# A change to a kernel

A Trainium2 kernel in Tile for eight cores. Each change is traced through the code before it is run; then its result is given, and at the end why.

## The inputs

From the reference program:

~~~python
kernel_name = 'mk_macaron_d1_jaxref_r4_5462de'
~~~

The reference program's inputs, by name, type and shape, before any split over the cores:

~~~text
L0_attn_x: bfloat16 [2, 1024, 512]
L0_attn_Wu: bfloat16 [512, 512]
L0_attn_bu: bfloat16 [512]
L0_attn_Wv: bfloat16 [512, 512]
L0_attn_bv: bfloat16 [512]
L0_attn_Wg1: bfloat16 [128, 512]
L0_attn_bg1: bfloat16 [128]
L0_attn_Wg2: bfloat16 [512, 128]
L0_attn_bg2: bfloat16 [512]
L0_attn_conv_w: bfloat16 [512, 1, 3]
L0_attn_conv_b: bfloat16 [512]
L0_ffn_gate_weight: bfloat16 [8, 512]
L0_ffn_wi: bfloat16 [8, 512, 2048]
L0_ffn_wo: bfloat16 [8, 2048, 512]
~~~

## The kernel

This version passes the check below. Parts that the changes do not touch are left out, as marked.

~~~python
from contextlib import ExitStack
import ml_dtypes
import numpy as np
import concourse.bass as bass
import concourse.tile as tile
from concourse import mybir
DT = mybir.dt
F32, F16, BF16, I32 = DT.float32, DT.float16, DT.bfloat16, DT.int32
ALU = mybir.AluOpType
ACT = mybir.ActivationFunctionType
AX = mybir.AxisListType
ENG = mybir.EngineType
GROUPS = [list(range(8))]
ALL = ("core_a", "core_b", "hbm")
D = 512
CAP = 320
SLOTS = (128, 128, 64)
EPS = 1e-5
def input_shard_spec():
    return {
        "L0_ffn_wi": (ALL, None, None),
        "L0_ffn_wo": (ALL, None, None),
    }
def _const_f16():
    p = np.arange(128)
    neg = -(p[:, None] >= p[None, :]).astype(np.float32)
    iota = np.broadcast_to(p[None, :], (128, 128))
    return np.concatenate([np.eye(128), neg, np.ones((128, 128)), iota, np.full((128, 16), 1025.0)], 1).astype(np.float16)
def _const_f32():
    p = np.arange(128)
    c = np.arange(16)
    tok = c[None, :] * 128 + p[:, None] - 2048
    i3 = np.broadcast_to(np.array([1025, 1026, 1027])[None], (128, 3))
    i8 = np.broadcast_to(np.arange(8)[None] - 8, (128, 8))
    tk2 = np.stack([np.broadcast_to(128.0 * (c[None, :] - 16), (128, 16)), np.broadcast_to(p[:, None], (128, 16))], 2).reshape(128, 32)
    return np.concatenate([tok, i3, i8, np.zeros((128, 16)), tk2], 1).astype(np.float32)
def _const_core():
    out = np.zeros((8, 129), np.float32)
    for r in range(8):
        out[r, 0] = r - 8
        m = np.zeros((8, 12), np.float32)
        for q in range(8):
            if q // 4 != r // 4:
                continue
            m[q, 0:4] = q < r
            m[q, 4:8] = q == r + 1
            m[q, 8:12] = q == r - 1
        out[r, 1:97] = m.reshape(-1)
        cm = np.zeros((2, 16), np.float32)
        for i in range(2):
            cm[i, : 2 * r + i + 1] = 1
        out[r, 97:129] = cm.reshape(-1)
    return np.broadcast_to(out[:, None, :], (8, 128, 129)).copy()
def kernel(tc, ins, outs):
    with tc.manual_schedule(engines={ENG.PE, ENG.DVE, ENG.Activation, ENG.SP}):
        _kernel(tc, ins, outs)
def _kernel(tc, ins, outs):
    nc = tc.nc
    V, S, P, T = nc.vector, nc.scalar, nc.gpsimd, nc.tensor
# ... lines 60 to 65 left out
    def after(inst, prior, sync=False):
        cls = mybir.DependencyClass.Sync if sync else mybir.DependencyClass.NoSync
        tc.add_manual_dep(inst, prior.name, mybir.DependencyInfo(cls, mybir.DependencyReason.DATA), reason="order")
    with ExitStack() as es_:
        sb = es_.enter_context(tc.sbuf_pool(name="sb", bufs=1))
        dr = es_.enter_context(tc.tile_pool(name="dr", bufs=1, space=bass.MemoryType.DRAM))
        ph = es_.enter_context(tc.psum_pool(name="ph", bufs=3))
        po = es_.enter_context(tc.psum_pool(name="po", bufs=2))
        pt = es_.enter_context(tc.psum_pool(name="pt", bufs=2))
        pst = es_.enter_context(tc.psum_pool(name="ps", bufs=1))
        def t_(shape, dt, name):
            return sb.tile(shape, dt, name=name)
        def broadcast(name, pairs, early=300, outs=None):
            sends = []
            outs = outs or [o for o, _, _ in pairs]
            with ExitStack() as st:
                with tc.high_priority(offset=early):
                    cc = st.enter_context(tc.collective(replica_groups=GROUPS, shared_outs=outs, sems=1, stream=name))
                (r,) = cc.sems
                inc = 0
                for o, i, pat in pairs:
                    inc += cc.remote_dma_broadcast_einops(o, i, remote_sem=r, repeat=pat)
                    sends.append(list(nc.all_instructions())[-1])
                    if len(sends) > 1:
                        tc.declare_no_dep(sends[-1], sends[-2], reason="disjoint destinations")
                cc.wait_inc(r, inc, acquire=outs)
            return sends
        def load(eng, dst, src):
            return eng.dma_start(out=dst, in_=src)
        pid = nc.sync.partition_id()
        identb, gwr = t_([128, 128], BF16, "identb"), t_([8, D], BF16, "gwr")
        k16, k32, kc = t_([128, 528], F16, "k16"), t_([128, 75], F32, "k32"), t_([128, 129], F32, "kc")
        xo = t_([128, 2, D], BF16, "xo")
        wi, wo = t_([128, 4, 2048], BF16, "wi"), t_([128, 16, D], BF16, "wo")
        wur, wvr = t_([128, 4, D], BF16, "wur"), t_([128, 4, D], BF16, "wvr")
        wg1r, wg2r = t_([128, D], BF16, "wg1r"), t_([128, 4, 128], BF16, "wg2r")
# ... lines 102 to 109 left out
        def load_wi(g):
            return load(nc.sync, wi[:, :, 512 * g : 512 * g + 512], ins["L0_ffn_wi"][0, :, 512 * g : 512 * g + 512].rearrange("(k p) i -> p k i", p=128)).ins
        def load_wo(g):
            return load(nc.sync, wo[:, 4 * g : 4 * g + 4, :], ins["L0_ffn_wo"][0, 512 * g : 512 * g + 512, :].rearrange("(k p) d -> p k d", p=128)).ins
# ... lines 114 to 116 left out
        for row, nm, k in ((0, "bu", 4), (4, "bv", 4), (8, "bg1", 1), (9, "conv_b", 4)):
            load(nc.sync, vec[row : row + k, :], ins["L0_attn_" + nm][:].rearrange("(k p) -> k p", p=128))
        load(nc.sync, cw[:], ins["L0_attn_conv_w"][:, 0, :].rearrange("(k p) t -> p k t", p=128))
        load(nc.sync, cb[:], ins["L0_attn_conv_b"][:].unsqueeze(0))
        load(nc.sync, bg2[:], ins["L0_attn_bg2"][:].unsqueeze(0))
        load(nc.sync, wg1r[:], ins["L0_attn_Wg1"][:, :])
        load(nc.sync, wg2r[:], ins["L0_attn_Wg2"][:, :].rearrange("(k p) d -> p k d", p=128))
        identh, negl, onesh, iotah = (k16[:, 128 * i : 128 * i + 128] for i in range(4))
        c1025 = k16[:, 512:528]
        tokm, iota3, iota8, zer16 = k32[:, 0:16], k32[:, 16:19], k32[:, 19:27], k32[:, 27:43]
        tk2 = k32[:, 43:75].rearrange("p (c w) -> p c w", w=2)
        pidm8 = kc[:, 0:1]
        cmask = kc[:, 1:97].rearrange("p (q c) -> p q c", q=8)
        colmask = kc[:, 97:129].rearrange("p (i c) -> p i c", i=2)
        onesb = t_([128, 128], BF16, "onesb")
        V.memset(onesb[:], 1.0)
        ones1 = t_([1, 256], F16, "ones1")
        V.memset(ones1[:], 1.0)
        mhalf = t_([128, 2], F32, "mhalf")
# ... lines 136 to 141 left out
        xg = [t_([128, D], BF16, f"xg{j}") for j in range(3)]
        rg = [t_([128, D], F16, f"rg{j}") for j in range(3)]
        sg = [t_([128, 4], F32, f"sg{j}") for j in range(3)]
        for j in range(3):
            V.memset(xg[j][:], 0.0)
        def preload(func):
            S.activation(scr[:], one1[:], func)
        eb = dr.tile([3, 8, 128, D], F16, name="eb")
        nb = [dr.tile([8, 2, 128, D], F16, name="nb")][0]
        sd = dr.tile([8, 2, 128, 4], F32, name="sd")
        xb = dr.tile([8, 2, 128, D], BF16, name="xb")
        gwT = t_([128, 4, 8], BF16, "gwT")
        pg = pt.tile([128, 4, 8], BF16, name="pt_t")
# ... lines 155 to 157 left out
        pgs = pst.tile([128, 64], F32, name="ps_t")
# ... lines 159 to 163 left out
        V.tensor_tensor(glo[:], gwf[:], ghi[:], op=ALU.subtract)
        def stats(src, name):
            mv, st = t_([128, 2], F32, name + "mv"), t_([128, 6], F32, name + "st")
            rs = t_([128, 1], F32, name + "rs")
            V.bn_stats(st[:], src)
            V.bn_aggr(mv[:], st[:])
            V.tensor_scalar(rs[:], mv[:, 1:2], EPS, None, op0=ALU.add)
            pw = P.tensor_tensor(rs[:], rs[:], mhalf[:, 0:1], op=ALU.pow).ins
            return mv, rs, pw
        def gate(lg, name):
            mx, eq, e8 = t_([128, 2], F32, name + "mx"), t_([128, 2, 8], F32, name + "eq"), t_([128, 2], F32, name + "e8")
            V.tensor_reduce(mx[:], lg[:], axis=AX.X, op=ALU.max)
            for i in range(2):
                V.scalar_tensor_tensor(eq[:, i, :], lg[:, i, :], mx[:, i : i + 1], iota8, op0=ALU.is_equal, op1=ALU.mult)
            V.tensor_reduce(e8[:], eq[:], axis=AX.X, op=ALU.min)
            return mx, e8
        def top_prob(ll, mx, rs, name):
            nb_, ex, sm = t_([128, 2], F32, name + "nb"), t_([128, 2, 8], F32, name + "ex"), t_([128, 2], F32, name + "sm")
            for i in range(2):
                V.scalar_tensor_tensor(nb_[:, i : i + 1], mx[:, i : i + 1], -1.0, rs[i], op0=ALU.mult, op1=ALU.mult)
                S.activation(ex[:, i, :], ll[:, i, :], ACT.Exp, bias=nb_[:, i : i + 1], scale=rs[i], accum_out=sm[:, i : i + 1])
            return sm
        def half_inverse(sm, name):
            hp = t_([128, 2], F32, name)
            V.reciprocal(hp[:], sm[:])
            V.tensor_scalar(hp[:], hp[:], 0.5, None, op0=ALU.mult)
            return hp
        c16w = {}
        for w in (1, 6):
            c16w[w] = t_([128, 3, w], F16, f"c16w{w}")
            V.memset(c16w[w][:], 0.0)
            V.memset(c16w[w][:, :, 0:1], 16.0)
        oh = t_([128, 2, 128, 8], F16, "oh")
        ioT = t_([128, 128, 8], F16, "ioT")
        def route(eall, payload, w, dt, name):
            ea = eall[:].rearrange("p r i -> p (r i)")
            m, s = t_([128, 16], F16, name + "m"), t_([128, 16], F16, name + "s")
            pr = pst.tile([128, 64], F32, name="ps_t")
            T.matmul(pr[:, 0:16], onesh, c1025, start=True, stop=False)
            V.tensor_scalar(m[:], ea, pidm8, None, op0=ALU.is_equal)
            V.tensor_tensor_scan(s[:], m[:], zer16, 0.0, op0=ALU.add, op1=ALU.add)
            T.matmul(pr[:, 0:16], negl, m[:], start=False, stop=False)
            T.matmul(pr[:, 0:16], onesh, s[:], start=False, stop=True)
            pay = t_([128, 16, w], dt, name + "pay")
            payload(pay, m)
            hi, lo = t_([128, 16], F16, name + "hi"), t_([128, 16], F16, name + "lo")
            V.tensor_scalar(hi[:], pr[:, 0:16], 1.0 / 128, -127.0 / 256, op0=ALU.mult, op1=ALU.add)
            eq3, r3 = t_([128, 16, 3], dt, name + "eq3"), t_([128, 16, 3, w], dt, name + "r3")
            V.scalar_tensor_tensor(lo[:], hi[:], -128.0, pr[:, 0:16], op0=ALU.mult, op1=ALU.add)
            V.tensor_tensor(eq3[:], hi[:].unsqueeze(2).to_broadcast([128, 16, 3]), iota3.unsqueeze(1).to_broadcast([128, 16, 3]), op=ALU.is_equal)
            P.tensor_tensor(r3[:], eq3[:].unsqueeze(3).to_broadcast([128, 16, 3, w]), pay[:].unsqueeze(2).to_broadcast([128, 16, 3, w]), op=ALU.mult)
            pi = po.tile([128, 3, w], F32, name="po_t")
            T.matmul(pi[:].rearrange("p j w -> p (j w)"), onesh, c16w[w][:].rearrange("p j w -> p (j w)"), start=True, stop=False)
            for g in range(2):
                V.tensor_tensor(oh[:, g], ioT[:], lo[:, 8 * g : 8 * g + 8].unsqueeze(1).to_broadcast([128, 128, 8]), op=ALU.is_equal)
                for c in range(8):
                    T.matmul(pi[:].rearrange("p j w -> p (j w)"), oh[:, g, :, c], r3[:, 8 * g + c].rearrange("p j w -> p (j w)"), start=False, stop=g * 8 + c == 15)
            return pi
        def warm(n, pool=None):
            pool = pool or pst
            pw = pool.tile([128, D], F32, name=pool.name + "_t")
            for _ in range(n):
                T.matmul(pw[:], identh, k16[:, 0:512], start=True, stop=True)
        hT_all = [t_([128, 16, 128], F16, f"hT{j}") for j in range(3)]
        def ffn_all(src, name, finish, filler):
            nTs = {}
            def tr(j):
                n = SLOTS[j]
                ptt = pt.tile([128, 4, 128], F16, name="pt_t")
                for k in range(4):
                    T.transpose(ptt[:, k, 0:n], src[j][0:n, 128 * k : 128 * k + 128], identh[0:n, 0:n])
                nTs[j] = t_([128, 4, 128], F16, f"{name}nT{j}")
                V.tensor_copy(nTs[j][:, 0:2, 0:n], ptt[:, 0:2, 0:n])
                (S.copy if j == 0 else V.tensor_copy)(nTs[j][:, 2:4, 0:n], ptt[:, 2:4, 0:n])
            def up(j, gs):
                n = SLOTS[j]
                for g in gs:
                    pht = ph.tile([128, 4, 128], F32, name="ph_t")
                    for c in range(4):
                        ic = 4 * g + c
                        for k in range(4):
                            T.matmul(pht[:, c, 0:n], wi[:, k, 128 * ic : 128 * ic + 128], nTs[j][:, k, 0:n], start=k == 0, stop=k == 3)
                    S.activation(hT_all[j][:, 4 * g : 4 * g + 4, 0:n], pht[:, :, 0:n], ACT.Gelu)
            def down(j):
                n = SLOTS[j]
                pot = po.tile([128, D], F32, name="po_t")
                for ic in range(16):
                    T.matmul(pot[0:n, :], hT_all[j][:, ic, 0:n], wo[:, ic, :], start=ic == 0, stop=ic == 15)
                finish(j, n, pot)
            tr(0)
            filler()
            up(0, range(3))
            tr(1)
            up(0, [3])
            down(0)
            up(1, range(3))
            tr(2)
            up(1, [3])
            down(1)
            up(2, range(4))
            down(2)
        xT = t_([128, 4, 256], BF16, "xT")
        for i in range(2):
            ptx = pt.tile([128, 4, 128], BF16, name="pt_t")
# ... lines 268 to 276 left out
        plg = pst.tile([128, 2, 8], F32, name="ps_t")
# ... lines 278 to 282 left out
        eall0 = t_([128, 8, 2], F32, "eall0")
        broadcast("ea0", [(eall0[:], e0[:], "R p f -> S p R f")])
        sp0, sall0 = t_([128, 2, 4], BF16, "sp0"), t_([128, 8, 8], BF16, "sall0")
        V.tensor_copy(sp0[:, :, 0:2], ms0[:])
        sent0 = V.tensor_tensor(sp0[:, :, 2:4], ms0[:], sp0[:, :, 0:2], op=ALU.subtract).ins
        after(load_wi(1), sent0, sync=True)
# ... lines 289 to 294 left out
        for src, dst in ((wur, wuT),):
            for k in range(4):
                pw = pt.tile([128, 4, 128], BF16, name="pt_t")
# ... lines 298 to 302 left out
        sm0 = top_prob(lgs, mx0, [ms0[:, i, 1:2] for i in range(2)], "p0")
        Oo = t_([128, 2, 8], F16, "Oo")
        V.tensor_tensor(Oo[:], e0[:].unsqueeze(2).to_broadcast([128, 2, 8]), iota8.unsqueeze(1).to_broadcast([128, 2, 8]), op=ALU.is_equal)
        def pay0(pay, m):
            P.tensor_tensor(pay[:, :, 0:2], tk2, m[:].unsqueeze(2).to_broadcast([128, 16, 2]), op=ALU.mult)
            P.tensor_tensor(pay[:, :, 2:6], sall0[:].rearrange("p r (i w) -> p (r i) w", i=2), m[:].unsqueeze(2).to_broadcast([128, 16, 4]), op=ALU.mult)
        pi0 = route(eall0, pay0, 6, BF16, "r0")
        idx0 = t_([128, 3], I32, "idx0")
        with nc.allow_low_precision(reason="exact integers"):
            V.tensor_reduce(idx0[:], pi0[:, :, 0:2], axis=AX.X, op=ALU.add)
        ms3 = t_([128, 3, 2], F32, "ms3")
        preload(ACT.Gelu)
        V.tensor_reduce(ms3[:], pi0[:, :, 2:6].rearrange("p j (h w) -> p j w h", h=2), axis=AX.X, op=ALU.add)
        for j in range(3):
            n = SLOTS[j]
            P.indirect_dma_start(out=xg[j][0:n, :], out_offset=None, in_=x, in_offset=bass.IndirectOffsetOnAxis(ap=idx0[0:n, j : j + 1], axis=0), bounds_check=2047, oob_is_err=False)
        wg1T, wg2T = t_([128, 4, 128], BF16, "wg1T"), t_([128, 4, 128], BF16, "wg2T")
        bias = t_([128, 16], F32, "bias")
        pv = pt.tile([128, 16], BF16, name="pt_t")
        T.transpose(pv[:], vec[:], identb[0:16, 0:16])
        vecT = t_([128, 16], BF16, "vecT")
        S.copy(bias[:], pv[:])
        S.copy(vecT[:], pv[:])
        pm = po.tile([128, 5, 8], F32, name="po_t")
# ... lines 327 to 333 left out
        pw = pt.tile([128, 4, 128], BF16, name="pt_t")
# ... lines 335 to 337 left out
        pw = pt.tile([128, 4, 128], BF16, name="pt_t")
# ... lines 339 to 348 left out
        prk = pst.tile([128, 2, 8], F32, name="ps_t")
# ... lines 350 to 352 left out
        ng = [t_([128, D], F16, f"ng{j}") for j in range(3)]
        es = [t_([128, D], F16, f"es{j}") for j in range(3)]
        normed = []
        def norm_slots(j):
            n = SLOTS[j]
            normed.append(V.tensor_scalar(ng[j][0:n, :], xg[j][0:n, :], ms3[0:n, j, 0:1], ms3[0:n, j, 1:2], op0=ALU.subtract, op1=ALU.mult).ins)
        norm_slots(0)
        warm(4, ph)
        after(load_wo(0), normed[0], sync=True)
# ... lines 362 to 364 left out
        def own_slots():
            orr, ork, keep = t_([128, 2, 8], F32, "orr"), t_([128, 2], F32, "ork"), t_([128, 2], F32, "keep")
            V.tensor_tensor(orr[:], prk[:], Oo[:], op=ALU.mult)
            V.tensor_reduce(ork[:], orr[:], axis=AX.X, op=ALU.add)
            V.tensor_scalar(keep[:], ork[:], float(CAP), None, op0=ALU.is_lt)
            V.tensor_tensor(hp0[:], hp0[:], keep[:], op=ALU.mult)
            q1, q2 = t_([128, 2], F32, "q1"), t_([128, 2], F32, "q2")
            V.tensor_scalar(q1[:], ork[:], 128.0, 896.0, op0=ALU.is_ge, op1=ALU.mult)
            V.tensor_scalar(q2[:], ork[:], 256.0, 896.0, op0=ALU.is_ge, op1=ALU.mult)
            V.tensor_tensor(q1[:], q1[:], q2[:], op=ALU.add)
            V.tensor_tensor(q1[:], q1[:], ork[:], op=ALU.add)
            V.scalar_tensor_tensor(q2[:], e0[:], 128.0, q1[:], op0=ALU.mult, op1=ALU.add)
            V.scalar_tensor_tensor(q1[:], q2[:], 1024.0, keep[:], op0=ALU.add, op1=ALU.mult)
            ridx = t_([128, 2], I32, "ridx")
            V.tensor_copy(ridx[:], q1[:])
            return ridx
        identf = t_([128, 128], F32, "identf")
        cwf, dg = t_([128, 4, 3], F32, "cwf"), t_([128, 3, 4, 128], F16, "dg")
        tgh = t_([128, 3, 4, 8], F16, "tgh")
        got = {}
        def fin1(j, n, pot):
            V.tensor_copy(es[j][0:n, :], pot[0:n, :])
            broadcast(f"eb{j}", [(eb[j, :, 0:n, :], es[j][0:n, :], "R p f -> S R p f")])
        mgh = t_([128, 4, 8], F16, "mgh")
        cgh, cgl = t_([1, 2, 8], F16, "cgh"), t_([1, 2, 8], F16, "cgl")
        idx8, ss = t_([128, 8], I32, "idx8"), t_([128, 2, 4], F32, "ss")
        def fill1():
            norm_slots(1)
            norm_slots(2)
            V.memset(idx8[:], 2048)
            V.memset(ss[:], 0.0)
            V.tensor_copy(mgh[:], pm[:, 0:4, :])
            for i in range(2):
                V.tensor_copy(cgh[:, i, :], pm[0:1, 4, :])
                V.tensor_tensor(cgl[:, i, :], pm[0:1, 4, :], cgh[:, i, :], op=ALU.subtract)
            got["ridx"] = own_slots()
            V.tensor_copy(identf[:], identh)
            V.tensor_copy(cwf[:], cw[:])
            V.tensor_tensor(tgh[:], gwf[:].unsqueeze(1).to_broadcast([128, 3, 4, 8]), cwf[:].rearrange("p k a -> p a k").unsqueeze(3).to_broadcast([128, 3, 4, 8]), op=ALU.mult)
            for a in range(3):
                for k in range(4):
                    V.tensor_scalar(dg[:, a, k, :], identh, cwf[:, k, a : a + 1], None, op0=ALU.mult)
            for q in range(3):
                V.memset(rg[q][:], 0.0)
                V.memset(sg[q][:], 0.0)
        ffn_all(ng, "a", fin1, fill1)
        for src, dst in ((wvr, wvT),):
            for k in range(4):
                pw = pt.tile([128, 4, 128], BF16, name="pt_t")
                for r in range(4):
                    T.transpose(pw[:, r, :], src[:, r, 128 * k : 128 * k + 128], identb[:])
                S.copy(dst[:, k, :], pw[:].rearrange("p r c -> p (r c)"))
        preload(ACT.Sigmoid)
# ... lines 418 to 421 left out
        x1, x1p = t_([128, 2, D], F32, "x1"), [t_([128, 2, D], BF16, f"x1p{q}") for q in range(2)]
        x1T = [t_([128, 2, 4, 128], BF16, f"x1T{q}") for q in range(2)]
        n1, nT = t_([128, 2, D], F16, "n1"), t_([128, 4, 258], F16, "nT")
# ... lines 425 to 427 left out
        pot2 = [po.tile([128, D], F32, name="po_t") for i in range(2)]
        def x1_part(i, q, copy):
            T.matmul(pot2[i][:], identb[:], x1p[q][:, i, :], start=False, stop=False)
            ptf = ph.tile([128, 4, 128], BF16, name="ph_t")
            for k in range(4):
                T.transpose(ptf[:, k, :], x1p[q][:, i, 128 * k : 128 * k + 128], identb[:])
            return lambda: copy(x1T[q][:, i], ptf[:])
        def norm_part(i):
            ptn = pt.tile([128, 4, 128], F16, name="pt_t")
            for k in range(4):
                T.transpose(ptn[:, k, :], n1[:, i, 128 * k : 128 * k + 128], identh)
            S.copy(nT[:, :, 1 + 128 * i : 129 + 128 * i], ptn[:])
# ... lines 440 to 462 left out
        plg2 = pst.tile([128, 2, 8], F32, name="ps_t")
        def conv(i, a):
            for k in range(4):
                T.matmul(pot2[i][:, 128 * k : 128 * k + 128], nT[:, k, 128 * i + a : 128 * i + a + 128], dg[:, a, k, :], start=False, stop=False)
        def conv_gate(i, a):
            for k in range(4):
                T.matmul(plg2[:, i, :], nT[:, k, 128 * i + a : 128 * i + a + 128], tgh[:, a, k, :], start=False, stop=False)
        def proj(pht, w, c):
            for b in range(2):
                rc = 2 * c + b
                for k in range(4):
                    T.matmul(pht[:, b, :], w[:, k, 128 * rc : 128 * rc + 128], nTc[:, k, :], start=k == 0, stop=k == 3)
# ... lines 475 to 477 left out
        pht = ph.tile([128, 2, 256], F32, name="ph_t")
# ... lines 479 to 482 left out
        pu = [ph.tile([128, 2, 256], F32, name="ph_t")]
        proj(pu[0], wuT, 0)
        gt = t_([128, 4, 256], F32, "gt")
        for c in range(2):
            pgt = ph.tile([128, 2, 256], F32, name="ph_t")
# ... lines 488 to 493 left out
        pu.append(pt.tile([128, 2, 256], F32, name="pt_t"))
# ... lines 495 to 500 left out
        vb = t_([128, 4, 256], F32, "vb")
        for c in range(2):
            pht = pt.tile([128, 2, 256], F32, name="pt_t") if c == 0 else ph.tile([128, 2, 256], F32, name="ph_t")
# ... lines 504 to 538 left out
        for i in range(2):
            for rc in range(4):
                T.matmul(plg2[:, i, :], go[:, rc, 128 * i : 128 * i + 128], mgh[:, rc, :], start=False, stop=False)
        T.matmul(plg2f, ones1[:, 0:128], cgl[:].rearrange("p i e -> p (i e)"), start=False, stop=True)
        for rc in range(4):
            T.matmul(pot2[1][:], go[:, rc, 128:256], wuT[:, rc, :], start=False, stop=rc == 3)
        rsnd = t_([128, 2, D], F16, "rsnd")
        x2b = t_([128, 2, D], BF16, "x2b")
        ln2 = [stats(pot2[0][:], "s20")]
        mx2, e2 = gate(plg2, "g2")
        eall2 = t_([128, 8, 2], F32, "eall2")
        broadcast("ea2", [(eall2[:], e2[:], "R p f -> S p R f")])
        def rows(i):
            mv2, rs2, _ = ln2[i]
            V.tensor_scalar(rsnd[:, i, :], pot2[i][:], mv2[:, 0:1], rs2[:, 0:1], op0=ALU.subtract, op1=ALU.mult)
            S.copy(x2b[:, i, :], pot2[i][:])
        def nb_pairs():
            rows(0)
            yield nb[:, 0], rsnd[:, 0, :], "R p f -> S R p f"
            ln2.append(stats(pot2[1][:], "s21"))
            rows(1)
            yield nb[:, 1], rsnd[:, 1, :], "R p f -> S R p f"
        nb_sends = broadcast("nb", nb_pairs(), outs=[nb[:]])
        lg2 = t_([128, 2, 8], F32, "lg2")
        V.tensor_copy(lg2[:], plg2[:])
        sm2 = top_prob(lg2, mx2, [ln2[i][1][:, 0:1] for i in range(2)], "p2")
        preload(ACT.Gelu)
        def pay2(pay, m):
            P.tensor_tensor(pay[:, :, 0], tokm, m[:], op=ALU.mult)
        pi2 = route(eall2, pay2, 1, F16, "r2")
        idx2 = t_([128, 3], I32, "idx2")
        V.tensor_copy(idx2[:], pi2[:, :, 0])
        V.tensor_copy(idx8[:, 0:3], idx2[:])
        hp2 = half_inverse(sm2, "hp2")
        V.tensor_copy(ss[:, :, 0], hp2[:])
        for i in range(2):
            V.reciprocal(ss[:, i, 1:2], ln2[i][1][:])
            V.tensor_copy(ss[:, i, 2:3], ln2[i][0][:, 0:1])
        warm(19)
        def pull(dst, src, j):
            n = SLOTS[j]
            return P.indirect_dma_start(out=dst[j][0:n, :], out_offset=None, in_=src, in_offset=bass.IndirectOffsetOnAxis(ap=idx2[0:n, j : j + 1], axis=0), bounds_check=2047, oob_is_err=False).ins
        nbf = nb[:].rearrange("r i p f -> (r i p) f")
        ib = t_([128, 8, 8], I32, "ib")
        xs = [t_([128, 8, D], BF16, f"xs{i}") for i in range(2)]
        sends = []
        for i in range(2):
            half = D // 2 if i == 0 else D
            sends += broadcast(f"xb{i}", [(xs[i][:, :, c : c + half], x2b[:, i, c : c + half], "R p f -> S p R f") for c in range(0, D, half)], outs=[xs[i][:]])
            nc.sync.dma_start(out=out.rearrange("(r i p) d -> p i r d", i=2, p=128)[:, i], in_=xs[i][:])
        after(sends[0], nb_sends[1])
        g0 = pull(rg, nbf, 0)
        after(g0, sends[0])
        g1 = pull(rg, nbf, 1)
        g2 = pull(rg, nbf, 2)
        snds = broadcast("sd", [
            (sd[:].rearrange("r i p f -> r p i f"), ss[:], "R p i f -> S R p i f"),
            (ib[:], idx8[:].rearrange_multi_partition("(q p) f -> q p f", p=16), "R q p f -> S (R p) q f"),
        ])
        after(snds[0], g2)
        after(sends[1], snds[1])
        after(sends[1], g1, sync=True)
        after(sends[2], sends[1])
        sdf = sd[:].rearrange("r i p f -> (r i p) f")
        for j in range(3):
            after(pull(sg, sdf, j), sends[2])
        fs = [t_([128, D], BF16, f"fs{j}") for j in range(3)]
        y = [t_([128, D], F32, f"y{j}") for j in range(3)]
        fr = [t_([128, SLOTS[j] // 16, D], BF16, f"fr{j}") for j in range(3)]
        trig, scat = [], []
        def fin3(j, n, pot):
            V.tensor_scalar(y[j][0:n, :], rg[j][0:n, :], sg[j][0:n, 1:2], sg[j][0:n, 2:3], op0=ALU.mult, op1=ALU.add)
            V.scalar_tensor_tensor(fs[j][0:n, :], pot[0:n, :], sg[j][0:n, 0:1], y[j][0:n, :], op0=ALU.mult, op1=ALU.add)
            trig.append(broadcast(f"fr{j}", [(fr[j][:], fs[j][0:n, :].rearrange_multi_partition("(q p) f -> q p f", p=16), "R q p f -> S (R p) q f")])[0])
            group = []
            for q in range(n // 16):
                sc = P.indirect_dma_start(out=out, out_offset=bass.IndirectOffsetOnAxis(ap=ib[:, q, j : j + 1], axis=0), in_=fr[j][:, q, :], in_offset=None, bounds_check=2047, oob_is_err=False).ins
                tc.declare_no_dep(sc, group="scatter", reason="slots hold distinct tokens")
                tc.add_to_no_dep_group("scatter", sc)
                group.append(sc)
            scat.append(group)
        ffn_all(rg, "c", fin3, lambda: None)
        for j, k in ((1, 4), (2, 3)):
            after(trig[j], scat[j - 1][k - 1])
            after(scat[j - 1][k], trig[j])
~~~

## The check

Each version is built for the chip and then run in the instruction-level simulator with its race detector on. The run must end, and the outputs must be finite and agree with the reference within bounds. A version can fail by a data race, a semaphore race, a deadlock, NaN or inf, wrong values, a read of memory that it has not written, or a refusal by the build. The simulator fills memory that was never written with NaN and refuses most reads of bytes that still belong to an earlier tile. Tile gives a tile its slot at its first write; tiles of one tag take their slots in the order in which the code first writes them, while other ready work may be reordered; a deadlock over slots is found when the kernel is built.

## Change 1, to the kernel above

~~~diff
--- before.py
+++ after.py
@@ -24,16 +24,14 @@
 def _const_f16():
     p = np.arange(128)
     neg = -(p[:, None] >= p[None, :]).astype(np.float32)
-    iota = np.broadcast_to(p[None, :], (128, 128))
-    return np.concatenate([np.eye(128), neg, np.ones((128, 128)), iota, np.full((128, 16), 1025.0)], 1).astype(np.float16)
+    iota = np.broadcast_to(p[None, :] + 1, (128, 128))
+    return np.concatenate([np.eye(128), neg, np.ones((128, 128)), iota], 1).astype(np.float16)
 def _const_f32():
     p = np.arange(128)
     c = np.arange(16)
-    tok = c[None, :] * 128 + p[:, None] - 2048
-    i3 = np.broadcast_to(np.array([1025, 1026, 1027])[None], (128, 3))
     i8 = np.broadcast_to(np.arange(8)[None] - 8, (128, 8))
     tk2 = np.stack([np.broadcast_to(128.0 * (c[None, :] - 16), (128, 16)), np.broadcast_to(p[:, None], (128, 16))], 2).reshape(128, 32)
-    return np.concatenate([tok, i3, i8, np.zeros((128, 16)), tk2], 1).astype(np.float32)
+    return np.concatenate([i8, np.zeros((128, 16)), tk2], 1).astype(np.float32)
 def _const_core():
     out = np.zeros((8, 129), np.float32)
     for r in range(8):
@@ -94,7 +92,7 @@
             return eng.dma_start(out=dst, in_=src)
         pid = nc.sync.partition_id()
         identb, gwr = t_([128, 128], BF16, "identb"), t_([8, D], BF16, "gwr")
-        k16, k32, kc = t_([128, 528], F16, "k16"), t_([128, 75], F32, "k32"), t_([128, 129], F32, "kc")
+        k16, k32, kc = t_([128, 512], F16, "k16"), t_([128, 56], F32, "k32"), t_([128, 129], F32, "kc")
         xo = t_([128, 2, D], BF16, "xo")
         wi, wo = t_([128, 4, 2048], BF16, "wi"), t_([128, 16, D], BF16, "wo")
         wur, wvr = t_([128, 4, D], BF16, "wur"), t_([128, 4, D], BF16, "wvr")
@@ -122,9 +120,8 @@
         load(nc.sync, wg1r[:], ins["L0_attn_Wg1"][:, :])
         load(nc.sync, wg2r[:], ins["L0_attn_Wg2"][:, :].rearrange("(k p) d -> p k d", p=128))
         identh, negl, onesh, iotah = (k16[:, 128 * i : 128 * i + 128] for i in range(4))
-        c1025 = k16[:, 512:528]
-        tokm, iota3, iota8, zer16 = k32[:, 0:16], k32[:, 16:19], k32[:, 19:27], k32[:, 27:43]
-        tk2 = k32[:, 43:75].rearrange("p (c w) -> p c w", w=2)
+        iota8, zer16 = k32[:, 0:8], k32[:, 8:24]
+        tk2 = k32[:, 24:56].rearrange("p (c w) -> p c w", w=2)
         pidm8 = kc[:, 0:1]
         cmask = kc[:, 1:97].rearrange("p (q c) -> p q c", q=8)
         colmask = kc[:, 97:129].rearrange("p (i c) -> p i c", i=2)
@@ -140,7 +137,7 @@
         V.memset(one1[:], 1.0)
         scr = t_([128, 1], F32, "scr")
         xg = [t_([128, D], BF16, f"xg{j}") for j in range(3)]
-        rg = [t_([128, D], F16, f"rg{j}") for j in range(3)]
+        rg = [None] + [t_([128, D], F16, f"rg{j}") for j in (1, 2)]
         sg = [t_([128, 4], F32, f"sg{j}") for j in range(3)]
         for j in range(3):
             V.memset(xg[j][:], 0.0)
@@ -149,7 +146,6 @@
         eb = dr.tile([3, 8, 128, D], F16, name="eb")
         nb = [dr.tile([8, 2, 128, D], F16, name="nb")][0]
         sd = dr.tile([8, 2, 128, 4], F32, name="sd")
-        xb = dr.tile([8, 2, 128, D], BF16, name="xb")
         gwT = t_([128, 4, 8], BF16, "gwT")
         pg = pt.tile([128, 4, 8], BF16, name="pt_t")
         for k in range(4):
@@ -189,79 +185,64 @@
             V.tensor_scalar(hp[:], hp[:], 0.5, None, op0=ALU.mult)
             return hp
         c16w = {}
-        for w in (1, 6):
-            c16w[w] = t_([128, 3, w], F16, f"c16w{w}")
+        for w in (2, 6):
+            c16w[w] = t_([128, w], F16, f"c16w{w}")
             V.memset(c16w[w][:], 0.0)
-            V.memset(c16w[w][:, :, 0:1], 16.0)
-        oh = t_([128, 2, 128, 8], F16, "oh")
+            V.memset(c16w[w][:, 0:1], 16.0)
+        oh = [t_([128, 2, n, 8], F16, f"oh{j}") for j, n in enumerate(SLOTS)]
         ioT = t_([128, 128, 8], F16, "ioT")
-        def route(eall, payload, w, dt, name):
+        def ranks(eall, name):
             ea = eall[:].rearrange("p r i -> p (r i)")
             m, s = t_([128, 16], F16, name + "m"), t_([128, 16], F16, name + "s")
+            rk = t_([128, 3, 8, 2], F16, name + "rk")
             pr = pst.tile([128, 64], F32, name="ps_t")
-            T.matmul(pr[:, 0:16], onesh, c1025, start=True, stop=False)
             V.tensor_scalar(m[:], ea, pidm8, None, op0=ALU.is_equal)
             V.tensor_tensor_scan(s[:], m[:], zer16, 0.0, op0=ALU.add, op1=ALU.add)
-            T.matmul(pr[:, 0:16], negl, m[:], start=False, stop=False)
+            T.matmul(pr[:, 0:16], negl, m[:], start=True, stop=False)
             T.matmul(pr[:, 0:16], onesh, s[:], start=False, stop=True)
-            pay = t_([128, 16, w], dt, name + "pay")
-            payload(pay, m)
-            hi, lo = t_([128, 16], F16, name + "hi"), t_([128, 16], F16, name + "lo")
-            V.tensor_scalar(hi[:], pr[:, 0:16], 1.0 / 128, -127.0 / 256, op0=ALU.mult, op1=ALU.add)
-            eq3, r3 = t_([128, 16, 3], dt, name + "eq3"), t_([128, 16, 3, w], dt, name + "r3")
-            V.scalar_tensor_tensor(lo[:], hi[:], -128.0, pr[:, 0:16], op0=ALU.mult, op1=ALU.add)
-            V.tensor_tensor(eq3[:], hi[:].unsqueeze(2).to_broadcast([128, 16, 3]), iota3.unsqueeze(1).to_broadcast([128, 16, 3]), op=ALU.is_equal)
-            P.tensor_tensor(r3[:], eq3[:].unsqueeze(3).to_broadcast([128, 16, 3, w]), pay[:].unsqueeze(2).to_broadcast([128, 16, 3, w]), op=ALU.mult)
-            pi = po.tile([128, 3, w], F32, name="po_t")
-            T.matmul(pi[:].rearrange("p j w -> p (j w)"), onesh, c16w[w][:].rearrange("p j w -> p (j w)"), start=True, stop=False)
-            for g in range(2):
-                V.tensor_tensor(oh[:, g], ioT[:], lo[:, 8 * g : 8 * g + 8].unsqueeze(1).to_broadcast([128, 128, 8]), op=ALU.is_equal)
-                for c in range(8):
-                    T.matmul(pi[:].rearrange("p j w -> p (j w)"), oh[:, g, :, c], r3[:, 8 * g + c].rearrange("p j w -> p (j w)"), start=False, stop=g * 8 + c == 15)
+            V.scalar_tensor_tensor(rk[:, 0].rearrange("p r i -> p (r i)"), pr[:, 0:16], 1.0, m[:], op0=ALU.add, op1=ALU.mult)
+            return rk
+        def one_hot(rk, j, i):
+            n = SLOTS[j]
+            if j and i == 0:
+                V.tensor_scalar(rk[:, j], rk[:, 0], -128.0 * j, None, op0=ALU.add)
+            V.tensor_tensor(oh[j][:, i], ioT[:, 0:n], rk[:, j, :, i].unsqueeze(1).to_broadcast([128, n, 8]), op=ALU.is_equal)
+        def slot_sums(j, pay, w, halves=(0, 1), pi=None):
+            n = SLOTS[j]
+            if pi is None:
+                pi = po.tile([128, w], F32, name="po_t")
+                T.matmul(pi[0:n, :], onesh[:, 0:n], c16w[w][:], start=True, stop=False)
+            for i in halves:
+                for r in range(8):
+                    T.matmul(pi[0:n, :], oh[j][:, i, :, r], pay[:, 2 * r + i, :], start=False, stop=i == 1 and r == 7)
             return pi
         def warm(n, pool=None):
             pool = pool or pst
             pw = pool.tile([128, D], F32, name=pool.name + "_t")
             for _ in range(n):
                 T.matmul(pw[:], identh, k16[:, 0:512], start=True, stop=True)
-        hT_all = [t_([128, 16, 128], F16, f"hT{j}") for j in range(3)]
-        def ffn_all(src, name, finish, filler):
-            nTs = {}
-            def tr(j):
-                n = SLOTS[j]
-                ptt = pt.tile([128, 4, 128], F16, name="pt_t")
-                for k in range(4):
-                    T.transpose(ptt[:, k, 0:n], src[j][0:n, 128 * k : 128 * k + 128], identh[0:n, 0:n])
-                nTs[j] = t_([128, 4, 128], F16, f"{name}nT{j}")
-                V.tensor_copy(nTs[j][:, 0:2, 0:n], ptt[:, 0:2, 0:n])
-                (S.copy if j == 0 else V.tensor_copy)(nTs[j][:, 2:4, 0:n], ptt[:, 2:4, 0:n])
-            def up(j, gs):
-                n = SLOTS[j]
-                for g in gs:
-                    pht = ph.tile([128, 4, 128], F32, name="ph_t")
-                    for c in range(4):
-                        ic = 4 * g + c
-                        for k in range(4):
-                            T.matmul(pht[:, c, 0:n], wi[:, k, 128 * ic : 128 * ic + 128], nTs[j][:, k, 0:n], start=k == 0, stop=k == 3)
-                    S.activation(hT_all[j][:, 4 * g : 4 * g + 4, 0:n], pht[:, :, 0:n], ACT.Gelu)
-            def down(j):
-                n = SLOTS[j]
-                pot = po.tile([128, D], F32, name="po_t")
-                for ic in range(16):
-                    T.matmul(pot[0:n, :], hT_all[j][:, ic, 0:n], wo[:, ic, :], start=ic == 0, stop=ic == 15)
-                finish(j, n, pot)
-            tr(0)
-            filler()
-            up(0, range(3))
-            tr(1)
-            up(0, [3])
-            down(0)
-            up(1, range(3))
-            tr(2)
-            up(1, [3])
-            down(1)
-            up(2, range(4))
-            down(2)
+        def rows_T(src, nT, lo, n, split=False):
+            ptt = pt.tile([128, 4, 128], F16, name="pt_t")
+            for k in range(4):
+                T.transpose(ptt[:, k, 0:n], src[0:n, 128 * k : 128 * k + 128], identh[0:n, 0:n])
+            V.tensor_copy(nT[:, 0:2, lo : lo + n], ptt[:, 0:2, 0:n])
+            (S.copy if split else V.tensor_copy)(nT[:, 2:4, lo : lo + n], ptt[:, 2:4, 0:n])
+        def up(nT, hT, n, gs):
+            cpb = 4 if n <= 128 else 2
+            for g in gs:
+                pht = ph.tile([128, cpb, 512 // cpb], F32, name="ph_t")
+                for c in range(cpb):
+                    ic = cpb * g + c
+                    for k in range(4):
+                        T.matmul(pht[:, c, 0:n], wi[:, k, 128 * ic : 128 * ic + 128], nT[:, k, 0:n], start=k == 0, stop=k == 3)
+                S.activation(hT[:, cpb * g : cpb * g + cpb, 0:n], pht[:, :, 0:n], ACT.Gelu)
+        def down(hT, lo, n):
+            pot = po.tile([128, D], F32, name="po_t")
+            for ic in range(16):
+                T.matmul(pot[0:n, :], hT[:, ic, lo : lo + n], wo[:, ic, :], start=ic == 0, stop=ic == 15)
+            return pot
+        nT0, nT12 = t_([128, 4, 128], F16, "nT0"), t_([128, 4, 192], F16, "nT12")
+        hT0, hT12 = t_([128, 16, 128], F16, "hT0"), t_([128, 16, 192], F16, "hT12")
         xT = t_([128, 4, 256], BF16, "xT")
         for i in range(2):
             ptx = pt.tile([128, 4, 128], BF16, name="pt_t")
@@ -303,19 +284,40 @@
         sm0 = top_prob(lgs, mx0, [ms0[:, i, 1:2] for i in range(2)], "p0")
         Oo = t_([128, 2, 8], F16, "Oo")
         V.tensor_tensor(Oo[:], e0[:].unsqueeze(2).to_broadcast([128, 2, 8]), iota8.unsqueeze(1).to_broadcast([128, 2, 8]), op=ALU.is_equal)
-        def pay0(pay, m):
-            P.tensor_tensor(pay[:, :, 0:2], tk2, m[:].unsqueeze(2).to_broadcast([128, 16, 2]), op=ALU.mult)
-            P.tensor_tensor(pay[:, :, 2:6], sall0[:].rearrange("p r (i w) -> p (r i) w", i=2), m[:].unsqueeze(2).to_broadcast([128, 16, 4]), op=ALU.mult)
-        pi0 = route(eall0, pay0, 6, BF16, "r0")
-        idx0 = t_([128, 3], I32, "idx0")
-        with nc.allow_low_precision(reason="exact integers"):
-            V.tensor_reduce(idx0[:], pi0[:, :, 0:2], axis=AX.X, op=ALU.add)
-        ms3 = t_([128, 3, 2], F32, "ms3")
+        pay0, tkb = t_([128, 16, 6], BF16, "pay0"), t_([128, 16, 2], BF16, "tkb")
+        P.tensor_copy(tkb[:], tk2)
+        P.tensor_copy(pay0[:, :, 0:2], tk2)
+        P.tensor_copy(pay0[:, :, 2:6], sall0[:].rearrange("p r (i w) -> p (r i) w", i=2))
+        idx0, ms3 = t_([128, 3], I32, "idx0"), t_([128, 3, 2], F32, "ms3")
+        def slot_index(dst, pi, n):
+            with nc.allow_low_precision(reason="exact integers"):
+                V.tensor_reduce(dst, pi[0:n, 0:2], axis=AX.X, op=ALU.add)
+        def slot_stats(j, pi):
+            n = SLOTS[j]
+            V.tensor_reduce(ms3[0:n, j, :], pi[0:n, 2:6].rearrange("p (h w) -> p w h", h=2), axis=AX.X, op=ALU.add)
+        def pull0(j):
+            n = SLOTS[j]
+            P.indirect_dma_start(out=xg[j][0:n, :], out_offset=None, in_=x, in_offset=bass.IndirectOffsetOnAxis(ap=idx0[0:n, j : j + 1], axis=0), bounds_check=2047, oob_is_err=False)
+        rk0 = ranks(eall0, "r0")
+        one_hot(rk0, 0, 0)
+        one_hot(rk0, 0, 1)
+        pi0 = slot_sums(0, pay0, 6)
+        one_hot(rk0, 2, 0)
+        slot_index(idx0[:, 0:1], pi0, 128)
+        pull0(0)
+        one_hot(rk0, 1, 0)
+        one_hot(rk0, 1, 1)
+        pi1 = slot_sums(1, pay0, 6)
+        slot_stats(0, pi0)
         preload(ACT.Gelu)
-        V.tensor_reduce(ms3[:], pi0[:, :, 2:6].rearrange("p j (h w) -> p j w h", h=2), axis=AX.X, op=ALU.add)
-        for j in range(3):
-            n = SLOTS[j]
-            P.indirect_dma_start(out=xg[j][0:n, :], out_offset=None, in_=x, in_offset=bass.IndirectOffsetOnAxis(ap=idx0[0:n, j : j + 1], axis=0), bounds_check=2047, oob_is_err=False)
+        one_hot(rk0, 2, 1)
+        slot_index(idx0[:, 1:2], pi1, 128)
+        pull0(1)
+        pi2 = slot_sums(2, pay0, 6)
+        slot_stats(1, pi1)
+        slot_index(idx0[0:64, 2:3], pi2, 64)
+        pull0(2)
+        slot_stats(2, pi2)
         wg1T, wg2T = t_([128, 4, 128], BF16, "wg1T"), t_([128, 4, 128], BF16, "wg2T")
         bias = t_([128, 16], F32, "bias")
         pv = pt.tile([128, 16], BF16, name="pt_t")
@@ -378,7 +380,6 @@
             ridx = t_([128, 2], I32, "ridx")
             V.tensor_copy(ridx[:], q1[:])
             return ridx
-        identf = t_([128, 128], F32, "identf")
         cwf, dg = t_([128, 4, 3], F32, "cwf"), t_([128, 3, 4, 128], F16, "dg")
         tgh = t_([128, 3, 4, 8], F16, "tgh")
         got = {}
@@ -387,27 +388,35 @@
             broadcast(f"eb{j}", [(eb[j, :, 0:n, :], es[j][0:n, :], "R p f -> S R p f")])
         mgh = t_([128, 4, 8], F16, "mgh")
         cgh, cgl = t_([1, 2, 8], F16, "cgh"), t_([1, 2, 8], F16, "cgl")
-        idx8, ss = t_([128, 8], I32, "idx8"), t_([128, 2, 4], F32, "ss")
+        ss = t_([128, 2, 4], F32, "ss")
         def fill1():
             norm_slots(1)
             norm_slots(2)
-            V.memset(idx8[:], 2048)
             V.memset(ss[:], 0.0)
             V.tensor_copy(mgh[:], pm[:, 0:4, :])
             for i in range(2):
                 V.tensor_copy(cgh[:, i, :], pm[0:1, 4, :])
                 V.tensor_tensor(cgl[:, i, :], pm[0:1, 4, :], cgh[:, i, :], op=ALU.subtract)
             got["ridx"] = own_slots()
-            V.tensor_copy(identf[:], identh)
             V.tensor_copy(cwf[:], cw[:])
             V.tensor_tensor(tgh[:], gwf[:].unsqueeze(1).to_broadcast([128, 3, 4, 8]), cwf[:].rearrange("p k a -> p a k").unsqueeze(3).to_broadcast([128, 3, 4, 8]), op=ALU.mult)
             for a in range(3):
                 for k in range(4):
                     V.tensor_scalar(dg[:, a, k, :], identh, cwf[:, k, a : a + 1], None, op0=ALU.mult)
             for q in range(3):
-                V.memset(rg[q][:], 0.0)
+                if q:
+                    V.memset(rg[q][:], 0.0)
                 V.memset(sg[q][:], 0.0)
-        ffn_all(ng, "a", fin1, fill1)
+        rows_T(ng[0], nT0, 0, 128, split=True)
+        fill1()
+        up(nT0, hT0, 128, range(4))
+        rows_T(ng[1], nT12, 0, 128)
+        rows_T(ng[2], nT12, 128, 64)
+        up(nT12, hT12, 192, [0])
+        fin1(0, 128, down(hT0, 0, 128))
+        up(nT12, hT12, 192, range(1, 8))
+        fin1(1, 128, down(hT12, 0, 128))
+        fin1(2, 64, down(hT12, 128, 64))
         for src, dst in ((wvr, wvT),):
             for k in range(4):
                 pw = pt.tile([128, 4, 128], BF16, name="pt_t")
@@ -543,81 +552,132 @@
         for rc in range(4):
             T.matmul(pot2[1][:], go[:, rc, 128:256], wuT[:, rc, :], start=False, stop=rc == 3)
         rsnd = t_([128, 2, D], F16, "rsnd")
-        x2b = t_([128, 2, D], BF16, "x2b")
         ln2 = [stats(pot2[0][:], "s20")]
         mx2, e2 = gate(plg2, "g2")
         eall2 = t_([128, 8, 2], F32, "eall2")
         broadcast("ea2", [(eall2[:], e2[:], "R p f -> S p R f")])
+        nbs = [t_([128, 8, D], F16, f"nbs{i}") for i in range(2)]
         def rows(i):
             mv2, rs2, _ = ln2[i]
             V.tensor_scalar(rsnd[:, i, :], pot2[i][:], mv2[:, 0:1], rs2[:, 0:1], op0=ALU.subtract, op1=ALU.mult)
-            S.copy(x2b[:, i, :], pot2[i][:])
-        def nb_pairs():
-            rows(0)
-            yield nb[:, 0], rsnd[:, 0, :], "R p f -> S R p f"
-            ln2.append(stats(pot2[1][:], "s21"))
-            rows(1)
-            yield nb[:, 1], rsnd[:, 1, :], "R p f -> S R p f"
-        nb_sends = broadcast("nb", nb_pairs(), outs=[nb[:]])
+        rows(0)
+        sends = broadcast("nb0", [(nbs[0][:], rsnd[:, 0, :], "R p f -> S p R f")])
+        ln2.append(stats(pot2[1][:], "s21"))
         lg2 = t_([128, 2, 8], F32, "lg2")
         V.tensor_copy(lg2[:], plg2[:])
+        rows(1)
+        for c in (0, 256):
+            sends += broadcast(f"nb1{c}", [(nbs[1][:, :, c : c + 256], rsnd[:, 1, c : c + 256], "R p f -> S p R f")])
+        rk2 = ranks(eall2, "r2")
+        one_hot(rk2, 0, 0)
+        one_hot(rk2, 0, 1)
         sm2 = top_prob(lg2, mx2, [ln2[i][1][:, 0:1] for i in range(2)], "p2")
         preload(ACT.Gelu)
-        def pay2(pay, m):
-            P.tensor_tensor(pay[:, :, 0], tokm, m[:], op=ALU.mult)
-        pi2 = route(eall2, pay2, 1, F16, "r2")
-        idx2 = t_([128, 3], I32, "idx2")
-        V.tensor_copy(idx2[:], pi2[:, :, 0])
-        V.tensor_copy(idx8[:, 0:3], idx2[:])
+        one_hot(rk2, 2, 0)
+        one_hot(rk2, 2, 1)
         hp2 = half_inverse(sm2, "hp2")
         V.tensor_copy(ss[:, :, 0], hp2[:])
         for i in range(2):
             V.reciprocal(ss[:, i, 1:2], ln2[i][1][:])
             V.tensor_copy(ss[:, i, 2:3], ln2[i][0][:, 0:1])
-        warm(19)
+        one_hot(rk2, 1, 0)
+        one_hot(rk2, 1, 1)
+        nbd = broadcast("nbd", [(nb[:, i], rsnd[:, i, :], "R p f -> S R p f") for i in range(2)], outs=[nb[:]])
+        sst = t_([128, 8, 2, 4], F32, "sst")
+        sds = broadcast("sd", [
+            (sst[:].rearrange("p r i f -> p r (i f)"), ss[:].rearrange("p i f -> p (i f)"), "R p f -> S p R f"),
+            (sd[:].rearrange("r i p f -> r p i f"), ss[:], "R p i f -> S R p i f"),
+        ], outs=[sst[:], sd[:]])
+        after(nbd[0], sends[2])
+        after(sds[0], nbd[0])
+        after(nbd[1], sds[1])
+        psel = [ph.tile([128, 2, 128], F32, name="ph_t") for _ in range(2)]
+        zer1 = t_([1, 128], F16, "zer1")
+        P.memset(zer1[:], 0.0)
+        for q in range(2):
+            T.matmul(psel[q][:].rearrange("p k n -> p (k n)"), zer1[:], ones1[:], start=True, stop=False)
+        def select(i, q):
+            for r in range(8):
+                for k in range(2):
+                    T.matmul(psel[q][:, k, :], nbs[i][:, r, 256 * q + 128 * k : 256 * q + 128 * k + 128], oh[0][:, i, :, r], start=False, stop=i == 1 and r == 7 and k == 1)
+        select(0, 0)
+        select(0, 1)
+        pi2 = [slot_sums(0, tkb, 2), None, slot_sums(2, tkb, 2)]
+        warm(4)
+        select(1, 0)
+        V.tensor_copy(nT0[:, 0:2, :], psel[0][:])
+        select(1, 1)
+        S.copy(nT0[:, 2:4, :], psel[1][:])
+        idx2 = t_([128, 3], I32, "idx2")
+        slot_index(idx2[:, 0:1], pi2[0], 128)
+        slot_index(idx2[0:64, 2:3], pi2[2], 64)
         def pull(dst, src, j):
             n = SLOTS[j]
             return P.indirect_dma_start(out=dst[j][0:n, :], out_offset=None, in_=src, in_offset=bass.IndirectOffsetOnAxis(ap=idx2[0:n, j : j + 1], axis=0), bounds_check=2047, oob_is_err=False).ins
         nbf = nb[:].rearrange("r i p f -> (r i p) f")
-        ib = t_([128, 8, 8], I32, "ib")
+        sdf = sd[:].rearrange("r i p f -> (r i p) f")
         xs = [t_([128, 8, D], BF16, f"xs{i}") for i in range(2)]
-        sends = []
-        for i in range(2):
-            half = D // 2 if i == 0 else D
-            sends += broadcast(f"xb{i}", [(xs[i][:, :, c : c + half], x2b[:, i, c : c + half], "R p f -> S p R f") for c in range(0, D, half)], outs=[xs[i][:]])
-            nc.sync.dma_start(out=out.rearrange("(r i p) d -> p i r d", i=2, p=128)[:, i], in_=xs[i][:])
-        after(sends[0], nb_sends[1])
-        g0 = pull(rg, nbf, 0)
-        after(g0, sends[0])
-        g1 = pull(rg, nbf, 1)
-        g2 = pull(rg, nbf, 2)
-        snds = broadcast("sd", [
-            (sd[:].rearrange("r i p f -> r p i f"), ss[:], "R p i f -> S R p i f"),
-            (ib[:], idx8[:].rearrange_multi_partition("(q p) f -> q p f", p=16), "R q p f -> S (R p) q f"),
-        ])
-        after(snds[0], g2)
-        after(sends[1], snds[1])
-        after(sends[1], g1, sync=True)
-        after(sends[2], sends[1])
-        sdf = sd[:].rearrange("r i p f -> (r i p) f")
-        for j in range(3):
-            after(pull(sg, sdf, j), sends[2])
-        fs = [t_([128, D], BF16, f"fs{j}") for j in range(3)]
-        y = [t_([128, D], F32, f"y{j}") for j in range(3)]
-        fr = [t_([128, SLOTS[j] // 16, D], BF16, f"fr{j}") for j in range(3)]
+        outv = out.rearrange("(r i p) d -> p i r d", i=2, p=128)
+        def base(i, r):
+            if r % 4 == 3:
+                S.activation(xs[i][:, r, :], nbs[i][:, r, :], ACT.Identity, bias=sst[:, r, i, 2:3], scale=sst[:, r, i, 1:2])
+                nc.sync.dma_start(out=outv[:, i, r - 3 : r + 1], in_=xs[i][:, r - 3 : r + 1, :])
+            else:
+                V.tensor_scalar(xs[i][:, r, :], nbs[i][:, r, :], sst[:, r, i, 1:2], sst[:, r, i, 2:3], op0=ALU.mult, op1=ALU.add)
+        fs = [t_([128, D + 2], BF16, f"fs{j}") for j in range(3)]
+        y = [x1[:, 0, :], x1[:, 1, :], vb[:, 0:2, :].rearrange("p k n -> p (k n)")]
         trig, scat = [], []
-        def fin3(j, n, pot):
-            V.tensor_scalar(y[j][0:n, :], rg[j][0:n, :], sg[j][0:n, 1:2], sg[j][0:n, 2:3], op0=ALU.mult, op1=ALU.add)
-            V.scalar_tensor_tensor(fs[j][0:n, :], pot[0:n, :], sg[j][0:n, 0:1], y[j][0:n, :], op0=ALU.mult, op1=ALU.add)
-            trig.append(broadcast(f"fr{j}", [(fr[j][:], fs[j][0:n, :].rearrange_multi_partition("(q p) f -> q p f", p=16), "R q p f -> S (R p) q f")])[0])
+        def fin3(j, pot, cuts):
+            n = SLOTS[j]
+            V.scalar_tensor_tensor(fs[j][0:n, 0:D], pot[0:n, :], sg[j][0:n, 0:1], y[j][0:n], op0=ALU.mult, op1=ALU.add)
             group = []
-            for q in range(n // 16):
-                sc = P.indirect_dma_start(out=out, out_offset=bass.IndirectOffsetOnAxis(ap=ib[:, q, j : j + 1], axis=0), in_=fr[j][:, q, :], in_offset=None, bounds_check=2047, oob_is_err=False).ins
-                tc.declare_no_dep(sc, group="scatter", reason="slots hold distinct tokens")
-                tc.add_to_no_dep_group("scatter", sc)
-                group.append(sc)
+            for lo, hi in cuts:
+                fr = t_([128, (hi - lo) // 16, D + 2], BF16, f"fr{j}{lo}")
+                trig.append(broadcast(f"fr{j}{lo}", [(fr[:], fs[j][lo:hi, :].rearrange_multi_partition("(q p) f -> q p f", p=16), "R q p f -> S (R p) q f")])[0])
+                for q in range((hi - lo) // 16):
+                    sc = P.indirect_dma_start(out=out, out_offset=bass.IndirectOffsetOnAxis(ap=fr[:, q, D : D + 2].bitcast(I32), axis=0), in_=fr[:, q, 0:D], in_offset=None, bounds_check=2047, oob_is_err=False).ins
+                    tc.declare_no_dep(sc, group="scatter", reason="slots hold distinct tokens")
+                    tc.add_to_no_dep_group("scatter", sc)
+                    group.append(sc)
             scat.append(group)
-        ffn_all(rg, "c", fin3, lambda: None)
-        for j, k in ((1, 4), (2, 3)):
-            after(trig[j], scat[j - 1][k - 1])
-            after(scat[j - 1][k], trig[j])
+        def keep_index(j):
+            n = SLOTS[j]
+            V.tensor_copy(fs[j][0:n, D : D + 2].bitcast(I32), idx2[0:n, j : j + 1])
+        def base_rows(j, src):
+            n = SLOTS[j]
+            V.tensor_scalar(y[j][0:n], src, sg[j][0:n, 1:2], sg[j][0:n, 2:3], op0=ALU.mult, op1=ALU.add)
+        up(nT0, hT0, 128, [0])
+        pi2[1] = slot_sums(1, tkb, 2)
+        slot_index(idx2[:, 1:2], pi2[1], 128)
+        keep_index(0)
+        for i in range(2):
+            for r in range(4):
+                base(i, r)
+        pull(sg, sdf, 0)
+        up(nT0, hT0, 128, [1])
+        up(nT0, hT0, 128, [2])
+        for i in range(2):
+            for r in range(4, 8):
+                base(i, r)
+        up(nT0, hT0, 128, [3])
+        for j in (1, 2):
+            pull(rg, nbf, j)
+            pull(sg, sdf, j)
+            keep_index(j)
+        pn = pt.tile([128, 4, 128], F16, name="pt_t")
+        for k in range(4):
+            T.transpose(pn[:, k, :], nT0[:, k, :], identh)
+        base_rows(0, pn[:].rearrange("p k d -> p (k d)"))
+        fin3(0, down(hT0, 0, 128), ((0, 64), (64, 128)))
+        rows_T(rg[1], nT0, 0, 128)
+        base_rows(1, rg[1][:, :])
+        up(nT0, hT12, 128, range(4))
+        fin3(1, down(hT12, 0, 128), ((0, 128),))
+        rows_T(rg[2], nT0, 0, 64)
+        base_rows(2, rg[2][0:64, :])
+        up(nT0, hT0, 64, range(4))
+        fin3(2, down(hT0, 0, 64), ((0, 64),))
+        after(trig[1], trig[0])
+        for t, j, k in ((2, 1, 4), (3, 2, 3)):
+            after(trig[t], scat[j - 1][k - 1])
+            after(scat[j - 1][k], trig[t])
~~~

### Trace

1. Hunks in order.
 - Constants: `iota` becomes 1..128; `k16` is 512 wide, `k32` is 56.
 - `rg[0]`, `xb`, `identf`, `idx8`, `ib`, `x2b` go.
 - `route` splits into `ranks`, `one_hot`, `slot_sums`; `oh` becomes three tiles; `po_t` gets one tile per slot group.
 - `ffn_all` splits into `rows_T`, `up`, `down`, with shared `nT0`, `nT12`, `hT0`, `hT12`.
 - The first route gains per-group index and stats.
 - The first FFN runs groups 1 and 2 as one 192-wide `up`.
 - The tail gains `nbs`, `sst`, `psel` (two `ph_t` banks), base rows from `nbs`, an index inside `fs`, and four `fr` broadcasts.

2. Constant widths. 4·128 = 512 fits `k16`; 8+16+32 = 56 fits `k32`. The views 0:8, 8:24 and 24:56 match the concatenation. The loads and the writer of `ioT` lie in omitted lines, as might uses of removed names; no printed line uses one.

3. Do ranks still meet the iota? `negl` gives minus the count of set p' ≥ p in the column, and `onesh` times the inclusive scan gives the count through that column. Their sum is the number of earlier tokens. `op0=ALU.add, op1=ALU.mult` with `m` stores rank+1, or 0 for strangers. Rank 0 stores 1 and hits slot 0; rank 127 stores 128 and hits slot 127; rank 128 gives 129, which becomes 1 after −128 and hits slot 0 of group 1. A stranger gives 0, −128 or −256 and matches nothing. F16 holds these integers. `start=True` now sits on the `negl` matmul over the same 16 columns, so the lost 1025 matmul leaves no uncleared bits.

4. Does an unmasked `pay0` leak? The stationary `oh[j][:, i, :, r]` is zero for strangers, so no. `c16w` adds 16·128 = 2048 in column 0. Token column c adds 128(c−16), and column 1 adds p, giving 128c+p. The middle token c=7, p=5 gives 901, and the last, c=15, p=127, gives 2047. An empty slot gives 2048, beyond `bounds_check=2047`. The column index `2 * r + i` matches c. bf16 holds these values exactly. The F16 `oh` against bf16 payload was already the pairing of the old width-6 route.

5. Partial writes. Group 2 writes `idx0[0:64, 2:3]` and `ms3[0:64, 2]`; `pull0(2)` and `norm_slots(2)` read 0:64. `idx2` follows the same extents, including `keep_index(2)`. `rk[:, j]` is made at i = 0, ahead of each i = 1 use.

6. Can `po_t`, two slots, jam? First route: pi0, pi1, then pi2 needs pi0 freed. Its readers `slot_index` and `slot_stats(0, pi0)` precede, and no DVE entry before them needs pi2. Then `pm` needs pi1, read earlier than anything waiting for `pm`. Tail: `pi2[0]` follows `pot2[0]`, whose readers are stats and `rows(0)`; `pi2[2]` follows `pot2[1]`, read by `rows(1)`. `pi2[1]` needs `pi2[0]` freed by `slot_index(idx2[:, 0:1]...)`, which on DVE waits only on the selections and sums already ahead on PE. The three `down` tiles follow `pi2[2]`, `pi2[1]`, and the first `pot`, all read by then. The order closes.

7. `ps_t`, one slot: the tail's `ranks` needs `plg2` gone. `gate` and `V.tensor_copy(lg2[:], plg2[:])` stand before it on DVE, and `top_prob` reads `lg2`. `warm(4)` needs `pr`, read into `rk`. No jam.

8. `psel`. Each is [128, 2, 128] F32, 1 KiB in its own bank. `zer1` (written by `P.memset`) times `ones1` [1,256] writes all 256 columns with `start=True`, so the bits are set. The 32 selecting matmuls per q then add. The PSUM page of the Trainium skill says a matmul without `first_mm` adds where the bit is set, so k = 1 is not disturbed by k = 0. The k = 0 half ends without a `stop` of its own; the last matmul into the bank, at k = 1, has it, and that page says `last_mm` has no observable effect on hardware. Output is [d, slot], with d = 256q+128k, landing in `nT0` columns 0:2 and 2:4. Zero weights meet finite `nbs`, so nothing turns NaN. `ph` has three slots, and both `psel` copies precede the first tail `up`.

9. Who writes `nbs` and `sst`? `nb0` fills `nbs[0]`; two broadcasts fill columns 0:256 and 256:512 of `nbs[1]`, disjoint bytes. Each `wait_inc` acquires its own slice. `select(1, q)` touches just half q, and `base` touches both. `sst` gets `ss` as (i f), matching [8,2,4], and field 1 is 1/rs, field 2 the mean. `ss` is complete on DVE before the `sd` broadcast is written.

10. Pool order: `nbd[0]`, `sds[0]`, `sds[1]`, `nbd[1]`. Is there a cycle? `sds` need `ss`, and `nbd` needs `rsnd`; neither needs the other's arrival. `sends[2]` is indeed the third element of one plus two sends. Across cores, no send waits on data that a peer sends later: `ea2` and `nb0` leave before anything waits on the result of a peer's select.

11. Base rows. r = 3 and 7 run on ScalarE as Identity with [128,1] bias and scale, then a DMA takes rows r−3..r. Rows 0..2 are DVE's; DVE and ACT writes are both tracked on `xs`. Identity has a loose-free table; the value is (x−mean)·rs/rs+mean with F16 rounding of about 2^-11, below bf16's own. Scatters touch the same `out` after the base DMAs; the no-dep group covers only scatters among themselves.

12. Index inside `fs`. The pitch is 514·2 = 1028 bytes and the offset 1024, both multiples of 4, so the SBUF page's alignment rule holds for the I32 view. `fr` rows have the same pitch. `keep_index(j)` writes before `fin3(j)` broadcasts; columns 0:D are written in `fin3`. Cuts (0,64) and (64,128) give four rows each of 16 partitions times 8 cores = 128.

13. Final edges: `trig` has four entries, and `scat` lengths are 8, 8, 4. Edges: trig0→trig1; scat[0][3]→trig2→scat[0][4]; scat[1][2]→trig3→scat[1][3]. Could trig2 need scat[0][4]? Its data come from `down(hT12)` and `rg[1]`, so no. Scat[0][4..7] read `fr064`, sent by trig1, whose only edge among these is from trig0. No cycle.

14. Reused storage. `y` lies over `x1` and `vb`; those names are tracked, and they are F32 [128,512]. `nT0` is rewritten by `rows_T(rg[1]...)` after `pn`'s transposes and `up` read it. `hT12` 128-wide is written in full before `down`. `up` at n = 192 uses [128,2,256] F32, one 2 KiB bank, with g to 7 giving ic to 15. PE transposes are 2-byte with even counts, as the PSUM page requires.

15. Space: `nbs` +16 KiB and `oh` +6 KiB, against about 16 KiB removed (`y` 6, `nTs` 3.5, `hT` 2, `x2b` 2, `rg0` 1, others). Growth is near 6 KiB; the total cannot be formed, and the listed large tiles come to roughly 175 KiB.

16. Forecast: no fault was met on the printed lines. The riskiest new access is the `psel` accumulation in sub-columns, opened by `T.matmul(psel[q][:].rearrange("p k n -> p (k n)"), zer1[:], ones1[:], start=True, stop=False)`. Next is the two-collective `nbs[1]`, whose slices are disjoint. A residual doubt is omitted lines and the total space. The expectation is a pass.

Verdict before the run: it passes the check (chance of passing: 77 in 100).

### Result

The version passed the check.

## Why change 1 passed

A near version deadlocked:

~~~text
concourse.bass_interp.DeadlockException: Deadlock detected!
Tile ps_t_1146 (needed by I-1149, InstMatmult from kernel.py::201) is waiting for a slot of tag 'ps_t' (without tag= or offset=, a tile's tag is its name) of pool 'ps' (bufs=1); all of that tag's slots are held by ps_t_891.
If the tiles on a line above must be live at the same time, raise bufs= for their tag or give some of them another tag.
Core 0, ins I-1150, InstMatmult from kernel.py::202 deadlocked waiting for instruction I-1149, InstMatmult from kernel.py::201 to start in instruction I-1150
[cut]
~~~

From that version to this one:

~~~diff
--- before.py
+++ after.py
@@ -564,4 +564,6 @@
         sends = broadcast("nb0", [(nbs[0][:], rsnd[:, 0, :], "R p f -> S p R f")])
         ln2.append(stats(pot2[1][:], "s21"))
+        lg2 = t_([128, 2, 8], F32, "lg2")
+        V.tensor_copy(lg2[:], plg2[:])
         rows(1)
         for c in (0, 256):
@@ -570,6 +572,4 @@
         one_hot(rk2, 0, 0)
         one_hot(rk2, 0, 1)
-        lg2 = t_([128, 2, 8], F32, "lg2")
-        V.tensor_copy(lg2[:], plg2[:])
         sm2 = top_prob(lg2, mx2, [ln2[i][1][:, 0:1] for i in range(2)], "p2")
         preload(ACT.Gelu)
~~~

The place where the near version broke is tag `ps_t` of the pool made with `tc.psum_pool(name="ps", bufs=1)`. `plg2` holds its only slot, and `ranks(eall2, "r2")` asks for that slot at the first write to `pr`, `T.matmul(pr[:, 0:16], negl, m[:], start=True, stop=False)`. The slot comes free only after the last reader of `plg2`.

In this version `V.tensor_copy(lg2[:], plg2[:])` stands before `ranks`. So VectorE, which `tc.manual_schedule` names among its engines and which the near version's deadlock shows keeping to the code's order here, finishes with `plg2` first.

The near version put that copy behind `ranks` and two `one_hot` calls. `ranks` ends with a VectorE instruction that reads `pr`, so the copy waited for `pr`, `pr` for the slot, and the slot for the copy. The message shows the middle link: `ps_t_1146` waits while `ps_t_891` holds the tag, and I-1150 waits for I-1149. It does not name the tiles, but its lines 201 and 202, counted from the hunk header `@@ -189,79 +185,64 @@`, are the two `pr` matmuls in `ranks`. The holder is then `plg2`, since the move of its copy behind `ranks(eall2, "r2")` is all that differs between the two versions. The passing kernel had the copy before `route(eall2, ...)`.

The rule, from the message and the slot behaviour stated with the check: a tile cannot take a slot whose holder is still to be read by an instruction queued behind one that needs the new tile. Nothing here was run on a chip.

The trace in hindsight. The forecast was right. Step 7 decided it: it named the single `ps_t` slot and closed it with `V.tensor_copy(lg2[:], plg2[:])` standing ahead of `ranks` on VectorE, the very line whose move deadlocked the near version. Step 16 ranked `psel` as the riskiest access instead. Step 2 rested on left-out loads and the unseen writer of `ioT`, and step 15 on a total that could not be formed; the pass settles the build and space doubts.

To carry over. When a change moves a PSUM read or a routing helper in a pool with one slot, check that the old tile's last read comes before the first instruction, on the reader's engine, that needs the new tile of that tag.
